# Median bisection: two large count pieces per step in place of four, re-laid scratch buffers in R4, and a new scheduling point between the count sum and its comparison

A Trainium2 kernel in raw Bass, reviewed for correctness before it was run.

## The reference

~~~python
import numpy as np
import jax
import jax.numpy as jnp
def _softmax(x, axis=-1):
    return jax.nn.softmax(x, axis=axis)
def _gelu(x):
    return jax.nn.gelu(x, approximate=True)
def _silu(x):
    return jax.nn.silu(x)
def _sigmoid(x):
    return jax.nn.sigmoid(x)
def _layernorm(x, axis=-1, eps=1e-5):
    m = jnp.mean(x, axis=axis, keepdims=True)
    v = jnp.var(x, axis=axis, keepdims=True)
    return (x - m) / jnp.sqrt(v + eps)
def _scatter_add(tgt, idx, src, axis=0):
    return tgt.at[idx].add(src)
def _segment_sum(src, seg, n):
    return jax.ops.segment_sum(src, seg, n)
kernel_name = 'mk_conv_seq_d2_conv_nchw64_d1e6c0'
def setup_inputs(seed: int = 0):
    np.random.seed(seed)
    _w = jnp.asarray
    def _rec_inputs():
        import jax
        import jax.numpy as jnp
        _gk = jax.random.key(seed)
        x = 0.000266 + 1 * jax.random.normal(jax.random.fold_in(_gk, 1), (16, 64, 128, 128), jnp.float32)
        return x
    x = _rec_inputs()
    def _L0_conv_setup():
        import jax, jax.numpy as jnp
        import numpy as np
        L = 1
        U = 2
        Q = 0.5
        NUMTAPS = 7
        KAISER_BETA = 6.0
        def make_kaiser_filter(fc, numtaps, beta=KAISER_BETA):
            m = np.arange(numtaps) - (numtaps - 1) / 2.0
            h = 2.0 * fc * np.sinc(2.0 * fc * m) * np.kaiser(numtaps, beta)
            h = h / h.sum()
            return h.astype(np.float32)
        def upfirdn2d(x, f, up=1, down=1, padding=0, gain=1.0):
            B, C, H, W = x.shape
            if up > 1:
                x = x.reshape(B, C, H, 1, W, 1)
                x = jnp.pad(x, ((0, 0), (0, 0), (0, 0), (0, up - 1), (0, 0), (0, up - 1)))
                x = x.reshape(B, C, H * up, W * up)
            p = int(padding)
            if p > 0:
                x = jnp.pad(x, ((0, 0), (0, 0), (p, p), (p, p)))
            fk = (f * jnp.asarray(gain, x.dtype) ** 0.5)[::-1].astype(x.dtype)
            k = fk.shape[0]
            Hc, Wc = (x.shape[2], x.shape[3])
            xf = x.reshape(B * C, 1, Hc, Wc)
            xf = jax.lax.conv_general_dilated(xf, fk.reshape(1, 1, 1, k), (1, 1), 'VALID')
            xf = jax.lax.conv_general_dilated(xf, fk.reshape(1, 1, k, 1), (1, 1), 'VALID')
            x = xf.reshape(B, C, xf.shape[2], xf.shape[3])
            if down > 1:
                x = x[:, :, ::down, ::down]
            return x
        key = jax.random.key(seed)
        x = jax.random.normal(key, (16, 64, 128, 128), dtype=jnp.float32)
        fc = 1.0 / (2.0 * L * U)
        lpf = jnp.asarray(make_kaiser_filter(fc, NUMTAPS))
        return {'x': x, 'lpf': lpf}
    _L0_conv_all = _L0_conv_setup()
    _L0_conv_in = {k: v for k, v in _L0_conv_all.items() if k in ('lpf', )}
    del _L0_conv_all
    def _L1_conv_setup():
        import jax, jax.numpy as jnp
        import numpy as np
        from jax import lax
        B, C, H, W = (4, 64, 128, 128)
        NUM_HEADS = 4
        D = C // NUM_HEADS
        SR1, SR2 = (8, 16)
        RED = 4
        EPS = 1e-05
        def _layernorm(x, gamma, beta):
            mu = jnp.mean(x, axis=-1, keepdims=True)
            var = jnp.var(x, axis=-1, keepdims=True)
            return (x - mu) * lax.rsqrt(var + EPS) * gamma + beta
        def _conv(x, w, stride, pad='VALID', groups=1):
            return lax.conv_general_dilated(x, w, (stride, stride), pad, dimension_numbers=('NCHW', 'OIHW', 'NCHW'), feature_group_count=groups)
        def _forward(x, fg_w1, fg_w2, q_w, q_b, sr1_w, sr1_b, ln1_g, ln1_b, kv1_w, kv1_b, sr2_w, sr2_b, ln2_g, ln2_b, kv2_w, kv2_b, dw_w, proj_w, proj_b):
            b, c, h, w = x.shape
            n = h * w
            spec = jnp.fft.rfft2(x, norm='ortho')
            mag = jnp.abs(spec)
            hid = jax.nn.gelu(jnp.einsum('bchw,oc->bohw', mag, fg_w1), approximate=False)
            gate = jax.nn.sigmoid(jnp.einsum('bchw,oc->bohw', hid, fg_w2))
            x_gated = jnp.fft.irfft2(spec * gate, s=(h, w), norm='ortho')
            xf = x + x_gated
            x_flat = xf.reshape(b, c, n).transpose(0, 2, 1)
            q = (x_flat @ q_w + q_b).reshape(b, n, NUM_HEADS, D).transpose(0, 2, 1, 3)
            def kv_path(sr_w, sr_b, ln_g, ln_b, kv_w, kv_b, stride):
                xs = _conv(xf, sr_w, stride) + sr_b[None, :, None, None]
                _, _, hs, ws = xs.shape
                xs_flat = _layernorm(xs.reshape(b, c, hs * ws).transpose(0, 2, 1), ln_g, ln_b)
                kv = xs_flat @ kv_w + kv_b
                k, v = (kv[..., :c], kv[..., c:])
                v_sp = v.transpose(0, 2, 1).reshape(b, c, hs, ws)
                v_sp = _conv(v_sp, dw_w, 1, pad=((1, 1), (1, 1)), groups=c)
                v = v_sp.reshape(b, c, hs * ws).transpose(0, 2, 1)
                return (k, v)
            k1, v1 = kv_path(sr1_w, sr1_b, ln1_g, ln1_b, kv1_w, kv1_b, SR1)
            k2, v2 = kv_path(sr2_w, sr2_b, ln2_g, ln2_b, kv2_w, kv2_b, SR2)
            k = jnp.concatenate([k1, k2], axis=1)
            v = jnp.concatenate([v1, v2], axis=1)
            nk = k.shape[1]
            k = k.reshape(b, nk, NUM_HEADS, D).transpose(0, 2, 1, 3)
            v = v.reshape(b, nk, NUM_HEADS, D).transpose(0, 2, 1, 3)
            scale = D ** (-0.5)
            attn = jax.nn.softmax(jnp.einsum('bhqd,bhkd->bhqk', q, k) * scale, axis=-1)
            out = jnp.einsum('bhqk,bhkd->bhqd', attn, v)
            out = out.transpose(0, 2, 1, 3).reshape(b, n, c)
            out = out @ proj_w + proj_b
            return out.transpose(0, 2, 1).reshape(b, c, h, w) + x
        key = jax.random.key(seed)
        ks = jax.random.split(key, 20)
        g = lambda i, shape, s=0.02: jax.random.normal(ks[i], shape, dtype=jnp.float32) * s
        inp = {'x': jax.random.normal(ks[0], (B, C, H, W), dtype=jnp.float32), 'fg_w1': g(1, (C // RED, C)), 'fg_w2': g(2, (C, C // RED)), 'q_w': g(3, (C, C)), 'q_b': g(4, (C,)), 'sr1_w': g(5, (C, C, SR1, SR1)), 'sr1_b': g(6, (C,)), 'ln1_g': 1.0 + g(7, (C,), 0.1), 'ln1_b': g(8, (C,), 0.1), 'kv1_w': g(9, (C, 2 * C)), 'kv1_b': g(10, (2 * C,)), 'sr2_w': g(11, (C, C, SR2, SR2)), 'sr2_b': g(12, (C,)), 'ln2_g': 1.0 + g(13, (C,), 0.1), 'ln2_b': g(14, (C,), 0.1), 'kv2_w': g(15, (C, 2 * C)), 'kv2_b': g(16, (2 * C,)), 'dw_w': g(17, (C, 1, 3, 3)), 'proj_w': g(18, (C, C)), 'proj_b': g(19, (C,))}
        return inp
    _L1_conv_all = _L1_conv_setup()
    _L1_conv_in = {k: v for k, v in _L1_conv_all.items() if k in ('fg_w1', 'fg_w2', 'q_w', 'q_b', 'sr1_w', 'sr1_b', 'ln1_g', 'ln1_b', 'kv1_w', 'kv1_b', 'sr2_w', 'sr2_b', 'ln2_g', 'ln2_b', 'kv2_w', 'kv2_b', 'dw_w', 'proj_w', 'proj_b', )}
    del _L1_conv_all
    return {
        "x": x,
        "L0_conv_lpf": _L0_conv_in["lpf"],
        "L1_conv_fg_w1": _L1_conv_in["fg_w1"],
        "L1_conv_fg_w2": _L1_conv_in["fg_w2"],
        "L1_conv_q_w": _L1_conv_in["q_w"],
        "L1_conv_q_b": _L1_conv_in["q_b"],
        "L1_conv_sr1_w": _L1_conv_in["sr1_w"],
        "L1_conv_sr1_b": _L1_conv_in["sr1_b"],
        "L1_conv_ln1_g": _L1_conv_in["ln1_g"],
        "L1_conv_ln1_b": _L1_conv_in["ln1_b"],
        "L1_conv_kv1_w": _L1_conv_in["kv1_w"],
        "L1_conv_kv1_b": _L1_conv_in["kv1_b"],
        "L1_conv_sr2_w": _L1_conv_in["sr2_w"],
        "L1_conv_sr2_b": _L1_conv_in["sr2_b"],
        "L1_conv_ln2_g": _L1_conv_in["ln2_g"],
        "L1_conv_ln2_b": _L1_conv_in["ln2_b"],
        "L1_conv_kv2_w": _L1_conv_in["kv2_w"],
        "L1_conv_kv2_b": _L1_conv_in["kv2_b"],
        "L1_conv_dw_w": _L1_conv_in["dw_w"],
        "L1_conv_proj_w": _L1_conv_in["proj_w"],
        "L1_conv_proj_b": _L1_conv_in["proj_b"],
    }
def reference(x, L0_conv_lpf, L1_conv_fg_w1, L1_conv_fg_w2, L1_conv_q_w, L1_conv_q_b, L1_conv_sr1_w, L1_conv_sr1_b, L1_conv_ln1_g, L1_conv_ln1_b, L1_conv_kv1_w, L1_conv_kv1_b, L1_conv_sr2_w, L1_conv_sr2_b, L1_conv_ln2_g, L1_conv_ln2_b, L1_conv_kv2_w, L1_conv_kv2_b, L1_conv_dw_w, L1_conv_proj_w, L1_conv_proj_b):
    import jax
    import jax.numpy as jnp
    def _L0_conv_ref(x, lpf):
        import jax, jax.numpy as jnp
        import numpy as np
        L = 1
        U = 2
        Q = 0.5
        NUMTAPS = 7
        KAISER_BETA = 6.0
        def make_kaiser_filter(fc, numtaps, beta=KAISER_BETA):
            m = np.arange(numtaps) - (numtaps - 1) / 2.0
            h = 2.0 * fc * np.sinc(2.0 * fc * m) * np.kaiser(numtaps, beta)
            h = h / h.sum()
            return h.astype(np.float32)
        def upfirdn2d(x, f, up=1, down=1, padding=0, gain=1.0):
            B, C, H, W = x.shape
            if up > 1:
                x = x.reshape(B, C, H, 1, W, 1)
                x = jnp.pad(x, ((0, 0), (0, 0), (0, 0), (0, up - 1), (0, 0), (0, up - 1)))
                x = x.reshape(B, C, H * up, W * up)
            p = int(padding)
            if p > 0:
                x = jnp.pad(x, ((0, 0), (0, 0), (p, p), (p, p)))
            fk = (f * jnp.asarray(gain, x.dtype) ** 0.5)[::-1].astype(x.dtype)
            k = fk.shape[0]
            Hc, Wc = (x.shape[2], x.shape[3])
            xf = x.reshape(B * C, 1, Hc, Wc)
            xf = jax.lax.conv_general_dilated(xf, fk.reshape(1, 1, 1, k), (1, 1), 'VALID')
            xf = jax.lax.conv_general_dilated(xf, fk.reshape(1, 1, k, 1), (1, 1), 'VALID')
            x = xf.reshape(B, C, xf.shape[2], xf.shape[3])
            if down > 1:
                x = x[:, :, ::down, ::down]
            return x
        B, C, H, W = x.shape
        q_in = jnp.quantile(x.reshape(B, C, -1), Q, axis=-1)
        x = x + jax.nn.relu(-q_in)[:, :, None, None]
        padding = lpf.shape[0] - 1
        y = upfirdn2d(x, lpf, up=U, padding=padding, gain=float(U) ** 2)
        y = jnp.maximum(y, 0.0)
        y = upfirdn2d(y, lpf, down=U, padding=0, gain=1.0)
        return y
    def _L1_conv_ref(x, fg_w1, fg_w2, q_w, q_b, sr1_w, sr1_b, ln1_g, ln1_b, kv1_w, kv1_b, sr2_w, sr2_b, ln2_g, ln2_b, kv2_w, kv2_b, dw_w, proj_w, proj_b):
        import jax, jax.numpy as jnp
        import numpy as np
        from jax import lax
        B, C, H, W = (4, 64, 128, 128)
        NUM_HEADS = 4
        D = C // NUM_HEADS
        SR1, SR2 = (8, 16)
        RED = 4
        EPS = 1e-05
        def _layernorm(x, gamma, beta):
            mu = jnp.mean(x, axis=-1, keepdims=True)
            var = jnp.var(x, axis=-1, keepdims=True)
            return (x - mu) * lax.rsqrt(var + EPS) * gamma + beta
        def _conv(x, w, stride, pad='VALID', groups=1):
            return lax.conv_general_dilated(x, w, (stride, stride), pad, dimension_numbers=('NCHW', 'OIHW', 'NCHW'), feature_group_count=groups)
        def _forward(x, fg_w1, fg_w2, q_w, q_b, sr1_w, sr1_b, ln1_g, ln1_b, kv1_w, kv1_b, sr2_w, sr2_b, ln2_g, ln2_b, kv2_w, kv2_b, dw_w, proj_w, proj_b):
            b, c, h, w = x.shape
            n = h * w
            spec = jnp.fft.rfft2(x, norm='ortho')
            mag = jnp.abs(spec)
            hid = jax.nn.gelu(jnp.einsum('bchw,oc->bohw', mag, fg_w1), approximate=False)
            gate = jax.nn.sigmoid(jnp.einsum('bchw,oc->bohw', hid, fg_w2))
            x_gated = jnp.fft.irfft2(spec * gate, s=(h, w), norm='ortho')
            xf = x + x_gated
            x_flat = xf.reshape(b, c, n).transpose(0, 2, 1)
            q = (x_flat @ q_w + q_b).reshape(b, n, NUM_HEADS, D).transpose(0, 2, 1, 3)
            def kv_path(sr_w, sr_b, ln_g, ln_b, kv_w, kv_b, stride):
                xs = _conv(xf, sr_w, stride) + sr_b[None, :, None, None]
                _, _, hs, ws = xs.shape
                xs_flat = _layernorm(xs.reshape(b, c, hs * ws).transpose(0, 2, 1), ln_g, ln_b)
                kv = xs_flat @ kv_w + kv_b
                k, v = (kv[..., :c], kv[..., c:])
                v_sp = v.transpose(0, 2, 1).reshape(b, c, hs, ws)
                v_sp = _conv(v_sp, dw_w, 1, pad=((1, 1), (1, 1)), groups=c)
                v = v_sp.reshape(b, c, hs * ws).transpose(0, 2, 1)
                return (k, v)
            k1, v1 = kv_path(sr1_w, sr1_b, ln1_g, ln1_b, kv1_w, kv1_b, SR1)
            k2, v2 = kv_path(sr2_w, sr2_b, ln2_g, ln2_b, kv2_w, kv2_b, SR2)
            k = jnp.concatenate([k1, k2], axis=1)
            v = jnp.concatenate([v1, v2], axis=1)
            nk = k.shape[1]
            k = k.reshape(b, nk, NUM_HEADS, D).transpose(0, 2, 1, 3)
            v = v.reshape(b, nk, NUM_HEADS, D).transpose(0, 2, 1, 3)
            scale = D ** (-0.5)
            attn = jax.nn.softmax(jnp.einsum('bhqd,bhkd->bhqk', q, k) * scale, axis=-1)
            out = jnp.einsum('bhqk,bhkd->bhqd', attn, v)
            out = out.transpose(0, 2, 1, 3).reshape(b, n, c)
            out = out @ proj_w + proj_b
            return out.transpose(0, 2, 1).reshape(b, c, h, w) + x
        return _forward(x, fg_w1, fg_w2, q_w, q_b, sr1_w, sr1_b, ln1_g, ln1_b, kv1_w, kv1_b, sr2_w, sr2_b, ln2_g, ln2_b, kv2_w, kv2_b, dw_w, proj_w, proj_b)
    def _gn(v, G=32, eps=1e-5):
        B_, C_, H_, W_ = v.shape
        g = v.reshape(B_, G, C_ // G, H_, W_)
        m = jnp.mean(g, axis=(2, 3, 4), keepdims=True)
        s = jnp.var(g, axis=(2, 3, 4), keepdims=True)
        return ((g - m) / jnp.sqrt(s + eps)).reshape(v.shape)
    def _ln_c(v, eps=1e-6):
        m = jnp.mean(v, axis=1, keepdims=True)
        s = jnp.var(v, axis=1, keepdims=True)
        return (v - m) / jnp.sqrt(s + eps)
    def _ln_t(v, eps=1e-5):
        m = jnp.mean(v, axis=-1, keepdims=True)
        s = jnp.var(v, axis=-1, keepdims=True)
        return (v - m) / jnp.sqrt(s + eps)
    def _to_tokens(v):
        B_, C_, H_, W_ = v.shape
        return v.reshape(B_, C_, H_ * W_).transpose(0, 2, 1)
    def _from_tokens(t, like):
        B_, C_, H_, W_ = like.shape
        return t.transpose(0, 2, 1).reshape(B_, C_, H_, W_)
    x = _L0_conv_ref(x, L0_conv_lpf)
    x = _L1_conv_ref(x, L1_conv_fg_w1, L1_conv_fg_w2, L1_conv_q_w, L1_conv_q_b, L1_conv_sr1_w, L1_conv_sr1_b, L1_conv_ln1_g, L1_conv_ln1_b, L1_conv_kv1_w, L1_conv_kv1_b, L1_conv_sr2_w, L1_conv_sr2_b, L1_conv_ln2_g, L1_conv_ln2_b, L1_conv_kv2_w, L1_conv_kv2_b, L1_conv_dw_w, L1_conv_proj_w, L1_conv_proj_b)
    return x
_drawn_inputs = setup_inputs
def setup_inputs(seed=0):
    import zlib
    import numpy as np
    out = dict(_drawn_inputs(seed))
    spreads = {}
    factors = {'L1_conv_fg_w1': 8.0,
     'L1_conv_fg_w2': 8.0,
     'L1_conv_q_w': 8.0,
     'L1_conv_q_b': 8.0,
     'L1_conv_sr1_w': 8.0,
     'L1_conv_sr1_b': 8.0,
     'L1_conv_ln1_g': 8.0,
     'L1_conv_ln1_b': 8.0,
     'L1_conv_kv1_w': 8.0,
     'L1_conv_kv1_b': 8.0,
     'L1_conv_sr2_w': 8.0,
     'L1_conv_sr2_b': 35.538,
     'L1_conv_ln2_g': 8.0,
     'L1_conv_ln2_b': 8.0,
     'L1_conv_kv2_w': 8.0,
     'L1_conv_kv2_b': 24.511,
     'L1_conv_dw_w': 8.0,
     'L1_conv_proj_w': 8.0,
     'L1_conv_proj_b': 8.0}
    for name, (base, spread) in spreads.items():
        noise = np.random.default_rng([zlib.crc32(name.encode()), seed]).standard_normal(out[name].shape)
        drawn = base * np.exp(spread * noise) if base else spread * noise
        out[name] = jnp.asarray(drawn.astype(out[name].dtype))
    for name, factor in factors.items():
        out[name] = (out[name] * factor).astype(out[name].dtype)
    return out
~~~

## The kernel before

This version passed the check below.

Parts that the change does not touch are left out, as marked.

~~~python
from contextlib import ExitStack
import numpy as np
import concourse.bass as bass
from concourse import mybir
F32 = mybir.dt.float32
BF16 = mybir.dt.bfloat16
ALU = mybir.AluOpType
ACT = mybir.ActivationFunctionType
AX = mybir.AxisListType
B, C, S = 16, 64, 128
NPIX = S * S
HALF = NPIX // 2
RANK = NPIX // 2
KH = 65
CK = 87
STEPS = 26
DC, AC = 896, 1152
REMW = np.array([61, 62, 63, 64, 65, 66, 125, 126, 127])
REMY = np.array([128, 129, 130, 131, 132, 256, 257, 258, 259, 260])
BIG = 1.0e30
SMALL = {}
_off = 0
for _n, _w in (("ident", 128), ("pair", 128), ("ones64", 64), ("cdft", 128), ("sdft", 128), ("nsdft", 128),
               ("fdft", 128), ("edft", 128), ("phalf", 128),
               ("ut", 261), ("dt", 384), ("d0", 64), ("d1", 64), ("ur", 80), ("w1", 32), ("w2", 128), ("qw", 128), ("qb", 1),
               ("sr1b", 1), ("sr2b", 1), ("ln1g", 1), ("ln1b", 1), ("ln2g", 1), ("ln2b", 1),
               ("kv1w", 128), ("kv2w", 128), ("k1b", 1), ("v1b", 1), ("k2b", 1), ("v2b", 1),
               ("dw", 9), ("pw", 128)):
    SMALL[_n] = (_off, _w)
    _off += _w
NSMALL = _off
class Queue:
    def __init__(self, sem):
        self.sem, self.count, self.ops, self.seen = sem, 0, [], {}
    def wait(self, *tokens):
        for t in tokens:
            if t is not None and self.seen.get(t[0], 0) < t[1]:
                self.seen[t[0]] = t[1]
                self.ops.append(lambda e, t=t: e.wait_ge(t[0], t[1]))
    def do(self, fn, *tokens, inc=True):
        self.wait(*tokens)
        if not inc:
            self.ops.append(fn)
            return None
        self.count += 1
        self.ops.append(lambda e: fn(e).then_inc(self.sem, 1))
        return (self.sem, self.count)
    def dma(self, sem, n, out, in_, *tokens):
        self.wait(*tokens)
        self.ops.append(lambda e: e.dma_start(out, in_).then_inc(sem, 16))
        return (sem, 16 * n)
    def run(self, e):
        for op in self.ops:
            op(e)
def program(nc, x, lev, msel, xh, small, sr1w, sr2w, restw, out, nb=B):
    ctx = ExitStack()
    with ctx:
        def sb(name, shape, dt=F32):
            return ctx.enter_context(nc.sbuf_tensor(name, shape, dt))
        def sem(name):
            return ctx.enter_context(nc.semaphore(name))
        cst = sb("cst", [128, NSMALL])
        sr1_s = sb("sr1_s", [128, 32, 64])
        sr2_s = sb("sr2_s", [128, 128, 64])
        R1 = sb("R1", [128, 10240])
        R2 = sb("R2", [128, 8448])
        Z = sb("Z", [128, C, S])
        R4 = sb("R4", [128, 8448])
        W = sb("Wk", [128, 3072])
        st = sb("st", [128, 64])
        sB = sb("sB", [128, C])
        ones = sb("ones", [64, 128])
        row = sb("row", [1, 128])
        selk = sb("selk", [64, 3, 4, 96], BF16)
        KST = sb("KST", [104, 4, 320], BF16)
        identb = sb("identb", [128, 128], BF16)
        ps = ctx.enter_context(nc.psum_tensor("ps", [128, 8, 512], F32))
        def c(name, rows=128):
            o, w = SMALL[name]
            return cst[0:rows, o:o + w]
        xc = R1[:, 0:HALF]
        junk = R4[:, 0:512].bitcast(BF16)
        junka = R4[:, 600:600 + AC // 2].bitcast(BF16)
        tmp = R4[:, 1200:3248]
        dg = R4[0:64, 3300:3364]
        XH = R2[:, 0:C * S].rearrange("p (c w) -> p c w", c=C)
        RE = R1[:, 0:C * KH].rearrange("p (c k) -> p c k", c=C)
        IM = R1[:, C * KH:2 * C * KH].rearrange("p (c k) -> p c k", c=C)
        MAG = R4[:, 0:66 * C].rearrange("p (k c) -> p k c", c=C)
        GATE = R4[:, 66 * C:132 * C].rearrange("p (k c) -> p k c", c=C)
        MAGT = R2[:, 0:33 * 128]
        HID = R2[0:32, 33 * 128:66 * 128]
        XF = R2[:, 0:S * C].rearrange("p (w c) -> p w c", c=C)
        XFT = R4[:, 0:64 * S].rearrange("p (v h) -> p v h", h=S)
        PB = R1[:, :].rearrange("p (b k n) -> p b k n", b=2, k=10)
        T1 = [W[:, 261 * i:261 * i + 261] for i in range(2)]
        Y = [W[:, 522 + 522 * i:1044 + 522 * i].rearrange("p (j n) -> p j n", j=2) for i in range(2)]
        VT = [W[:, 1566 + 261 * i:1827 + 261 * i] for i in range(2)]
        YR = [W[0:80, 2088 + 261 * i:2349 + 261 * i] for i in range(2)]
        T1R = W[0:72, 2610:2871]
        dr = R4[0:80, 7296:8320].rearrange("p (k n) -> p k n", k=8)
        XR = [W[:, 2872 + 72 * i:2944 + 72 * i].rearrange("p (g w) -> p g w", g=8) for i in range(2)]
        V = [R4[0:CK, 4224 + 1536 * i:5760 + 1536 * i].rearrange("p (i g n) -> p i g n", i=3, g=4) for i in range(2)]
        S1 = [W[:, 512 * i:512 * i + 512].rearrange("p (g k) -> p g k", g=4) for i in range(2)]
        SQR = [W[:, 1024 + 260 * i:1284 + 260 * i].rearrange("p (g k) -> p g k", g=4) for i in range(2)]
        SQI = [W[:, 1544 + 260 * i:1804 + 260 * i].rearrange("p (g k) -> p g k", g=4) for i in range(2)]
        A1 = [W[:, 512 * i:512 * i + 512].rearrange("p (g k) -> p g k", g=4) for i in range(2)]
        A2 = [W[:, 1024 + 512 * i:1536 + 512 * i].rearrange("p (g k) -> p g k", g=4) for i in range(2)]
        RR = [W[:, 2048 + 512 * i:2560 + 512 * i] for i in range(2)]
        XS, XQ, XN, KK = (R2[0:64, 320 * i:320 * i + 320] for i in range(4))
        VS = R2[0:64, 1280:1664]
        KS = R2[0:64, 1664:2144].bitcast(BF16).rearrange("p (l k) -> p l k", l=3)
        VX = R2[:, 2944:3328].rearrange("p (b k) -> p b k", b=12)
        XP = R2[:, 2944:3264]
        VP1 = R2[0:64, 2144:2468].rearrange("p (a b) -> p a b", a=18)
        VP2 = R2[0:64, 2468:2568].rearrange("p (a b) -> p a b", a=10)
        QL = R2[:, 3328:4352].bitcast(BF16)
        QH = sr1_s[:, 0:16, :].rearrange("p a b -> p (a b)").bitcast(BF16)
        QM = sr1_s[:, 16:32, :].rearrange("p a b -> p (a b)").bitcast(BF16)
        QS = [sr2_s[0:104, 64 * i:64 * i + 64, :].rearrange("p a b -> p (a b)").bitcast(BF16)
              .rearrange("p (h n) -> p h n", h=4) for i in range(2)]
        QS.append(R2[0:104, 4352:8448].bitcast(BF16).rearrange("p (h n) -> p h n", h=4))
        MX = [R2[:, 2576 + 16 * i:2592 + 16 * i].rearrange("p (a b) -> p a b", a=4) for i in range(2)]
        M8 = [R2[:, 2608 + 16 * i:2624 + 16 * i].bitcast(BF16).rearrange("p (a b c) -> p a b c", a=4, c=2)
              for i in range(2)]
        RD = [R2[:, 2640 + 16 * i:2656 + 16 * i].rearrange("p (a b) -> p a b", a=4) for i in range(2)]
        RX = [R2[:, 512 * i:512 * i + 512] for i in range(2)]
        MR = [W[0:8, 2560 + 256 * i:2816 + 256 * i].bitcast(BF16) for i in range(2)]
        OR = [W[:, 512 * i:512 * i + 512] for i in range(2)]
        ON = W[:, 1024:1536]
        RS = [W[:, 1536 + 512 * i:2048 + 512 * i] for i in range(2)]
        s_c, s_xc, s_out, s_init = sem("s_c"), sem("s_xc"), sem("s_out"), sem("s_init")
        s_xh = [sem(f"s_xh{i}") for i in range(8)]
        s_w1, s_w2, s_dr = sem("s_w1"), sem("s_w2"), sem("s_dr")
        s_qs = [sem(f"s_qs{i}") for i in range(3)]
        s_m = [sem(f"s_m{i}") for i in range(2)]
        sems = [sem("s_pe"), sem("s_act"), sem("s_dve"), sem("s_pool")]
        def queues():
            return [Queue(x) for x in sems] + [Queue(None)]
        def load_next(sp, it, *after):
            xr = x[bass.ds(it, 1), :, :].rearrange("a c (t n) -> (a t) c n", t=2)
            for t in range(2):
                tok = sp.dma(s_xc, t + 1, xc[64 * t:64 * t + 64, :], xr[t, :, :], *after)
            return tok
        def median(pe, act, dve, pool, t_xc, bank, bk, after):
            lo, cnt, g, mid, hi = st[:, 0:1], st[:, 1:9], st[:, 9:10], st[:, 10:11], st[:, 11:12]
            pm, other, hs = st[:, 12:14], st[:, 14:16], st[:, 16:16 + STEPS + 1]
            mm = st[:, 44:48]
            P0 = lambda n, rows=128: ps[0:rows, bank, 508:508 + n]
            for i in range(2):
                m1 = st[:, 50 + 4 * i:54 + 4 * i]
                for k in range(4):
                    a = dve.do(lambda e, i=i, k=k, m1=m1: e.tensor_reduce(m1[:, k:k + 1], xc[:, 2048 * k:2048 * k + 2048],
                                                                   axis=AX.X, op=(ALU.max, ALU.min)[i]), t_xc)
                    yield
                a = dve.do(lambda e, i=i, m1=m1: e.tensor_reduce(pm[:, i:i + 1], m1, axis=AX.X, op=(ALU.max, ALU.min)[i]), a)
            sw = pe.do(lambda e: e.matmul(P0(2), lhsT=c("pair"), rhs=pm, start=True, stop=True), a, bk[0])
            a = dve.do(lambda e: e.tensor_tensor(other, P0(2), pm, ALU.subtract), sw)
            bk[0] = free = a
            a1 = dve.do(lambda e: e.tensor_tensor(hi, other[:, 0:1], pm[:, 0:1], ALU.max), a)
            a2 = dve.do(lambda e: e.tensor_tensor(lo, other[:, 1:2], pm[:, 1:2], ALU.min))
            a = dve.do(lambda e: e.tensor_tensor(hs[:, 0:1], hi, lo, ALU.subtract), a1, a2)
            for k in range(STEPS):
                a = dve.do(lambda e, k=k: e.tensor_scalar(hs[:, k + 1:k + 2], hs[:, k:k + 1], 0.5, None, ALU.mult), a)
            s_ = None
            for k in range(STEPS):
                b = dve.do(lambda e, k=k: e.tensor_tensor(mid, lo, hs[:, k + 1:k + 2], ALU.add), a, a2)
                for i in range(4):
                    o = i * (DC + AC)
                    a = dve.do(lambda e, i=i, o=o: e.tensor_scalar(junk[:, 0:DC], xc[:, o:o + DC], mid, None, ALU.is_le, ALU.add,
                                                                   accum_out=cnt[:, i:i + 1]), b, t_xc, after, free, a)
                    s_ = act.do(lambda e, i=i, o=o: e.activation(junka, xc[:, o + DC:o + DC + AC], ACT.Sign, bias=mid,
                                                                 scale=-1.0, accum_out=cnt[:, 4 + i:5 + i]),
                                b, t_xc, after, free, s_)
                    yield
                for i in range(8):
                    free = p = pe.do(lambda e, i=i: e.matmul(P0(1), lhsT=c("pair" if i < 4 else "phalf"),
                                                             rhs=cnt[:, i:i + 1], start=i == 0, stop=i == 7),
                                     a, s_, bk[0], inc=i == 7)
                a = bk[0] = dve.do(lambda e: e.tensor_scalar(g, P0(1), float(RANK - 4 * AC), None, ALU.is_lt), p)
                a = dve.do(lambda e, k=k: e.scalar_tensor_tensor(lo, g, hs[:, k + 1:k + 2], lo, ALU.mult, ALU.add), a)
            b = dve.do(lambda e: e.tensor_tensor(hi, lo, hs[:, STEPS:STEPS + 1], ALU.add), a)
            for i in range(8):
                a = dve.do(lambda e, i=i: e.tensor_scalar(junk[:, 0:1024], xc[:, 1024 * i:1024 * i + 1024], hi, None,
                                                          ALU.is_le, ALU.add, accum_out=cnt[:, i:i + 1]), b, free, a)
                yield
            for i in range(8):
                free = p = pe.do(lambda e, i=i: e.matmul(P0(1), lhsT=c("pair"), rhs=cnt[:, i:i + 1], start=i == 0,
                                                         stop=i == 7), a, bk[0], inc=i == 7)
            a = bk[0] = dve.do(lambda e: e.tensor_scalar(g, P0(1), float(RANK) + 0.5, None, ALU.is_ge), p)
            a = None
            for i in range(4):
                xs = xc[:, 2048 * i:2048 * i + 2048]
                a = dve.do(lambda e, xs=xs: e.tensor_scalar(tmp, xs, hi, BIG, ALU.is_le, ALU.mult), b, a)
                a = pool.do(lambda e, xs=xs: e.tensor_tensor(tmp, tmp, xs, ALU.add), a)
                yield
                yield
                a = dve.do(lambda e, i=i: e.tensor_reduce(mm[:, i:i + 1], tmp, axis=AX.X, op=ALU.min), a)
                yield
            a = dve.do(lambda e: e.tensor_reduce(pm[:, 0:1], mm, axis=AX.X, op=ALU.min), a)
            sw = pe.do(lambda e: e.transpose(ps[0:1, bank, 384:512], pm[:, 0:1], c("ident")), a, bk[0])
            a = bk[0] = dve.do(lambda e: e.tensor_copy(row[:, :], ps[0:1, bank, 384:512]), sw)
            a = dve.do(lambda e: e.tensor_tensor(row[:, 0:64], row[:, 0:64], row[:, 64:128], ALU.min), a)
            yield
            sw = pe.do(lambda e: e.matmul(P0(1, 64), lhsT=row[0:1, 0:64], rhs=ones[0:1, 0:1], start=True, stop=True),
                       a, bk[0])
            v2, q = st[0:64, 48:49], st[0:64, 49:50]
            a = bk[0] = dve.do(lambda e: e.tensor_tensor(v2, P0(1, 64), hi[0:64], ALU.subtract), sw)
            a = dve.do(lambda e: e.tensor_scalar(g[0:64], g[0:64], -0.5, 0.5, ALU.mult, ALU.add), a)
            a = dve.do(lambda e: e.tensor_tensor(v2, v2, g[0:64], ALU.mult), a)
            a = dve.do(lambda e: e.tensor_tensor(q, v2, hi[0:64], ALU.add), a)
            a = dve.do(lambda e: e.tensor_scalar(q, q, -1.0, 0.0, ALU.mult, ALU.max), a)
            a = dve.do(lambda e: e.tensor_scalar(dg, c("ident", 64)[:, 0:64], q, None, ALU.mult), a)
            yield
            p = pe.do(lambda e: e.matmul(ps[:, bank, 448:512], lhsT=ones[:, :], rhs=dg, start=True, stop=True), a, bk[0])
            bk[0] = dve.do(lambda e: e.tensor_copy(sB[:, :], ps[:, bank, 448:512]), p)
            done.append(bk[0])
        done = []
        def loop(it):
            ob = out[bass.ds(it, 1), :, :]
            xr = xh[bass.ds(it, 1), :, :].rearrange("a h n -> (a h) n")
            t_xh = [sp.dma(s_xh[k], 1, R2[:, 1024 * k:1024 * k + 1024], xr[:, 1024 * k:1024 * k + 1024]) for k in range(8)]
            t_dr = sp.dma(s_dr, 1, R4[0:80, 7296:8320], restw)
            t_xc = load_next(sp, it)
            t_w1 = sp.dma(s_w1, 1, sr1_s[:, :, :], sr1w)
            t_w2 = sp.dma(s_w2, 1, sr2_s[:, :, :], sr2w)
            add = []
            for k in range(8):
                add.append(pool.do(lambda e, k=k: e.tensor_tensor(
                    XH[:, 8 * k:8 * k + 8, :], XH[:, 8 * k:8 * k + 8, :],
                    sB[:, 8 * k:8 * k + 8].unsqueeze(2).to_broadcast([128, 8, 128]), ALU.add), t_xh[k]))
            t_sb = None
            ut, dt = c("ut"), c("dt", CK).rearrange("p (j n) -> p j n", j=3)
# ... lines 234 to 238 left out
            done.clear()
            med = median(pe, act, dve, pool, t_xc, 7, bk7, add[7])
            def rest_in(r):
                k = r % 2
                for w0, w1, o in ((61, 67, 0), (125, 128, 6)):
                    tX[r] = pool.do(lambda e, w0=w0, w1=w1, o=o: e.tensor_copy(
                        XR[k][:, :, o:o + w1 - w0], XH[:, 8 * r:8 * r + 8, w0:w1]), add[r], tR.get(r - 2))
            def rest_up(r):
                p = pe.do(lambda e: e.matmul(ps[0:72, 7, 0:261], lhsT=XR[r % 2].rearrange("p g w -> p (g w)"), rhs=ut,
                                             start=True, stop=True), tX[r], bk7[0])
                bk7[0] = tR[r] = dve.do(lambda e: e.tensor_copy(T1R, ps[0:72, 7, 0:261]), p, tR.get(r - 1))
            def rest_up2(r):
                p = pe.do(lambda e: e.matmul(ps[0:80, 7, 0:261], lhsT=c("ur", 72), rhs=T1R, start=True, stop=True),
                          tR[r], bk7[0])
                bk7[0] = tR[r] = act.do(lambda e: e.activation(YR[r % 2], ps[0:80, 7, 0:261], ACT.Relu, scale=4.0),
                                        p, freeYR[r % 2])
            for n in range(C + 5):
# ... lines 256 to 260 left out
                if n < C:
                    p = pe.do(lambda e, n=n: e.matmul(ps[:, 0, 0:261], lhsT=XH[:, n, :], rhs=ut,
                                                      start=True, stop=True), add[n // 8], fA)
                    tA[n] = fA = act.do(lambda e, n=n: e.activation(T1[n % 2], ps[:, 0, 0:261], ACT.Copy),
                                        p, freeT[n % 2])
                m = n - 1
                if 0 <= m < C:
# ... lines 268 to 270 left out
                    for j in range(2):
                        p = pe.do(lambda e, j=j, k=k: e.matmul(ps[:, 1 + j, 0:261], lhsT=ut[:, 128 * j:128 * j + 128],
                                                               rhs=T1[k], start=True, stop=True), tA[m], fB, inc=j == 1)
                    freeT[k] = p
                    tB[m] = fB = act.do(lambda e, k=k: e.activation(Y[k], ps[:, 1:3, 0:261], ACT.Relu, scale=4.0),
                                        p, freeY[k])
                    if m % 8 == 0:
                        rest_up2(m // 8)
                m = n - 2
                if 0 <= m < C:
                    k, r = m % 2, m // 8
                    for j in range(2):
                        o = slice(64 * j, 64 * j + 64)
                        pe.do(lambda e, k=k, j=j, o=o: e.matmul(ps[o, 3 + k, 0:261], lhsT=c(f"d{j}"), rhs=Y[k][:, j, :],
                                                                start=True, stop=False), tB[m], tR[r], t_dr, fC[k], inc=False)
                    for j in range(2):
                        o = slice(64 * j, 64 * j + 64)
                        p = pe.do(lambda e, k=k, m=m, r=r, o=o: e.matmul(ps[o, 3 + k, 0:261], lhsT=dr[:, m % 8, o], rhs=YR[r % 2],
                                                                         start=False, stop=True), inc=j == 1)
                    freeY[k] = p
                    if m % 8 == 7:
# ... lines 292 to 294 left out
                if 0 <= m < C:
                    k, vb = m % 2, (m // 4) % 2
                    for i in range(3):
                        p = pe.do(lambda e, i=i, k=k: e.transpose(ps[0:CK, 5, 128 * i:128 * i + 128],
                                                                  VT[k][:, CK * i:CK * i + CK], c("ident")),
                                  tC[m], fT, inc=i == 2)
                    freeVT[k] = p
                    tV[m] = fT = dve.do(lambda e, m=m, vb=vb: e.tensor_copy(
                        V[vb][:, :, m % 4, :], ps[0:CK, 5, 0:384].rearrange("p (i n) -> p i n", i=3)), p, freeV[vb])
                m = n - 4
                if 0 <= m < C and m % 4 == 3:
                    gq, vb = m // 4, (m // 4) % 2
                    for i in range(3):
                        p = pe.do(lambda e, i=i, vb=vb: e.matmul(ps[:, 6, :], lhsT=dt[:, i, :], rhs=V[vb][:, i, :, :],
                                                                 start=i == 0, stop=i == 2), tV[m], fD, inc=i == 2)
                    freeV[vb] = p
                    tZ[gq] = fD = dve.do(lambda e, gq=gq: e.tensor_copy(
# ... lines 312 to 321 left out
            for n in range(17):
                if n < 16:
                    k = n % 2
                    for i in range(4):
                        p = pe.do(lambda e, n=n, i=i, k=k: e.matmul(
                            ps[:, k, 128 * i:128 * i + 128], lhsT=Z[:, 4 * n + i, :], rhs=c("fdft"),
                            start=True, stop=True), tZ[n], f1[k], inc=i == 3)
                    tS[n] = f1[k] = dve.do(lambda e, k=k: e.tensor_copy(
                        S1[k], ps[:, k, :].rearrange("p (g k) -> p g k", g=4)), p, freeS[k], freeT[0], freeT[1], freeY[0], freeY[1], freeVT[0], freeVT[1])
                m = n - 1
                if m >= 0:
# ... lines 333 to 335 left out
                    pe.do(lambda e, k=k, pr=pr: e.matmul(pr, lhsT=c("cdft"), rhs=S1[k][:, :, 0:65],
                                                         start=True, stop=False), tS[m], fr[k], fi[k], inc=False)
                    p1 = pe.do(lambda e, k=k, pr=pr: e.matmul(pr[:, :, 1:64], lhsT=c("sdft"), rhs=S1[k][:, :, 65:128],
                                                              start=False, stop=True))
                    pe.do(lambda e, k=k, pi=pi: e.matmul(pi, lhsT=c("nsdft"), rhs=S1[k][:, :, 0:65],
                                                         start=True, stop=False), inc=False)
                    p2 = pe.do(lambda e, k=k, pi=pi: e.matmul(pi[:, :, 1:64], lhsT=c("cdft"), rhs=S1[k][:, :, 65:128],
                                                              start=False, stop=True))
# ... lines 344 to 351 left out
                    tM = freeQ[k] = pool.do(lambda e, m=m, k=k: e.tensor_tensor(
                        MAG[:, 0:65, 4 * m:4 * m + 4].rearrange("p k g -> p g k"), SQR[k], SQI[k], ALU.add), q1, a, done[0])
            mz = dve.do(lambda e: e.memset(MAG[:, 65:66, :], 0.0), done[0])
            tq = act.do(lambda e: e.activation(MAG[:, 0:65, :], MAG[:, 0:65, :], ACT.Sqrt), tM)
            bk = [lC, lD]
            tT = []
            for grp in range(9):
                k = grp % 2
                np_ = 4 if grp < 8 else 1
                for i in range(np_):
                    p = pe.do(lambda e, grp=grp, i=i, k=k: e.transpose(
                        ps[:, 6 + k, 128 * i:128 * i + 128],
                        MAG[:, 2 * (4 * grp + i):2 * (4 * grp + i) + 2, :].rearrange("p k c -> p (k c)"),
                        c("ident")), tq, mz, bk[k], inc=i == np_ - 1)
                bk[k] = dve.do(lambda e, grp=grp, np_=np_, k=k: e.tensor_copy(
                    MAGT[:, 512 * grp:512 * grp + 128 * np_], ps[:, 6 + k, 0:128 * np_]), p, add[7], freeT[0], freeT[1], tX[7])
                tT.append(bk[k])
            lT = bk
            bk = [f1[0], f1[1]]
            tH = []
            for grp in range(9):
                k, w = grp % 2, 512 if grp < 8 else 128
                p = pe.do(lambda e, grp=grp, k=k, w=w: e.matmul(ps[0:32, k, 0:w], lhsT=c("w1"),
                                                                rhs=MAGT[:, 512 * grp:512 * grp + w],
# ... lines 376 to 382 left out
            for grp in range(9):
                k, np_ = grp % 2, 4 if grp < 8 else 1
                for i in range(np_):
                    pp = 4 * grp + i
                    p = pe.do(lambda e, pp=pp, i=i, k=k: e.matmul(
                        ps[:, 2 + k, 128 * i:128 * i + 128], lhsT=HID[:, 128 * pp:128 * pp + 128], rhs=c("w2", 32),
                        start=True, stop=True), tH[grp], bk[k], inc=i == np_ - 1)
                tG = bk[k] = act.do(lambda e, grp=grp, np_=np_, k=k: e.activation(
                    GATE[:, 8 * grp:8 * grp + 2 * np_, :].rearrange("p k c -> p (k c)"),
# ... lines 392 to 398 left out
            for n in range(18):
# ... lines 400 to 411 left out
                if 0 <= m < 16:
                    k = m % 2
                    for i in range(4):
                        o = ps[:, k, 128 * i:128 * i + 128]
                        pe.do(lambda e, o=o, i=i, k=k: e.matmul(o, lhsT=A1[k][:, i, :], rhs=c("cdft"),
                                                                start=True, stop=False), *tP[m], bI[k], inc=False)
                        p = pe.do(lambda e, o=o, i=i, k=k: e.matmul(o, lhsT=A2[k][:, i, :], rhs=c("sdft"),
                                                                    start=False, stop=True), inc=i == 3)
                    freeA[k] = p
                    tRR[m] = bI[k] = act.do(lambda e, k=k: e.activation(RR[k], ps[:, k, :], ACT.Copy), p, freeR[k])
                m = n - 2
                if 0 <= m:
# ... lines 424 to 427 left out
                    tX[m] = bJ[k] = dve.do(lambda e, m=m, k=k: e.tensor_tensor(
                        XF[:, :, 4 * m:4 * m + 4].rearrange("p w g -> p g w"),
                        ps[:, 2 + k, :].rearrange("p (g w) -> p g w", g=4), Z[:, 4 * m:4 * m + 4, :], ALU.add), p)
            lJ, lI = bJ, bI
            bk = [lT[0], lT[1]]
            tF = []
            pT = []
            for grp in range(16):
                k = grp % 2
                for i in range(4):
                    v = 4 * grp + i
                    p = pe.do(lambda e, v=v, i=i, k=k: e.transpose(
                        ps[:, 6 + k, 128 * i:128 * i + 128], XF[:, 2 * v:2 * v + 2, :].rearrange("p w c -> p (w c)"),
                        c("ident")), tX[15], bk[k], inc=i == 3)
                o = XFT[:, 4 * grp:4 * grp + 4, :]
                src = ps[:, 6 + k, :].rearrange("p (v h) -> p v h", h=S)
                if k:
                    bk[k] = act.do(lambda e, o=o, src=src: e.activation(o, src, ACT.Copy), p, a2, a4, tX[15])
                else:
                    bk[k] = dve.do(lambda e, o=o, src=src: e.tensor_copy(o, src), p, a2, a4, tX[15])
                tF.append(bk[k])
            lF = bk
            for n in range(32):
                i, j, r = n // 4, n % 4, 64 * (n % 2)
                p1 = pe.do(lambda e, n=n, i=i, j=j, r=r: e.matmul(
                    ps[r:r + 64, 0, 0:256].rearrange("p (a b) -> p a b", a=16), lhsT=sr1_s[:, n, :],
                    rhs=XFT[:, j::4, i::8], start=n < 2, stop=n >= 30), *lF, lI[0], t_w1, inc=n == 31)
            for n in range(128):
                i, j, r = n // 8, n % 8, 64 * (n % 2)
                p2 = pe.do(lambda e, n=n, i=i, j=j, r=r: e.matmul(
                    ps[r:r + 64, 1, 0:64].rearrange("p (a b) -> p a b", a=8), lhsT=sr2_s[:, n, :],
                    rhs=XFT[:, j::8, i::16], start=n < 2, stop=n >= 126), lI[1], t_w2, inc=n == 127)
            vz = dve.do(lambda e: e.memset(R2[0:64, 2144:2568], 0.0), *lF)
            a1 = act.do(lambda e: e.activation(XP[:, 0:256], ps[:, 0, 0:256], ACT.Copy), p1, *lF)
            a = dve.do(lambda e: e.tensor_copy(XP[:, 256:320], ps[:, 1, 0:64]), p2)
            p = pe.do(lambda e: e.matmul(ps[0:64, 2, 0:320], lhsT=c("pair")[:, 0:64], rhs=XP, start=True, stop=True),
                      a, a1, lJ[0])
            dve.do(lambda e: e.tensor_scalar(XS[:, 0:256], ps[0:64, 2, 0:256], c("sr1b", 64), None, ALU.add), p)
            a = dve.do(lambda e: e.tensor_scalar(XS[:, 256:320], ps[0:64, 2, 256:320], c("sr2b", 64), None, ALU.add))
            p = pe.do(lambda e: e.matmul(ps[0:64, 0, 0:320], lhsT=c("ones64", 64), rhs=XS[:, :], start=True, stop=True), a)
            a = dve.do(lambda e: e.tensor_tensor(XS[:, :], XS[:, :], ps[0:64, 0, 0:320], ALU.subtract), p)
            a = dve.do(lambda e: e.tensor_tensor(XQ[:, :], XS[:, :], XS[:, :], ALU.mult), a)
            p = pe.do(lambda e: e.matmul(ps[0:64, 1, 0:320], lhsT=c("ones64", 64), rhs=XQ[:, :], start=True, stop=True), a)
            a = dve.do(lambda e: e.tensor_scalar(XQ[:, :], ps[0:64, 1, 0:320], 1e-5, None, ALU.add), p)
            a = act.do(lambda e: e.activation(XQ[:, :], XQ[:, :], ACT.Sqrt), a)
            a = dve.do(lambda e: e.reciprocal(XQ[:, :], XQ[:, :]), a)
            a = dve.do(lambda e: e.tensor_tensor(XN[:, :], XS[:, :], XQ[:, :], ALU.mult), a)
            segs = ((0, 256, "1", VP1, 16), (256, 320, "2", VP2, 8))
            for s0, s1, n, vp, w in segs:
                b = dve.do(lambda e, s0=s0, s1=s1, n=n: e.tensor_scalar(
                    XN[:, s0:s1], XN[:, s0:s1], c(f"ln{n}g", 64), c(f"ln{n}b", 64), ALU.mult, ALU.add), a)
            for i, (s0, s1, n, vp, w) in enumerate(segs):
                o, _ = SMALL[f"kv{n}w"]
# ... lines 481 to 484 left out
                dve.do(lambda e, s0=s0, s1=s1, n=n, i=i: e.tensor_scalar(
                    KK[:, s0:s1], ps[0:64, 4 * i, s0:s1], c(f"k{n}b", 64), 0.25, ALU.add, ALU.mult), p)
                a = dve.do(lambda e, s0=s0, s1=s1, n=n, vp=vp, w=w, i=i: e.tensor_scalar(
                    vp[:, 1:w + 1, 1:w + 1], ps[0:64, 4 * i + 1, s0:s1].rearrange("p (a b) -> p a b", a=w),
                    c(f"v{n}b", 64), None, ALU.add), vz)
                dst = VS[:, 0:256] if n == "1" else VS[:, 256:320]
                dst = dst.rearrange("p (a b) -> p a b", a=w)
                o9, _ = SMALL["dw"]
                for tap in range(9):
# ... lines 494 to 496 left out
                    if tap == 0:
                        a = dve.do(lambda e, dst=dst, win=win, sc=sc: e.tensor_scalar(dst, win, sc, None, ALU.mult), a)
                    else:
                        a = dve.do(lambda e, dst=dst, win=win, sc=sc: e.scalar_tensor_tensor(
                            dst, win, sc, dst, ALU.mult, ALU.add), a)
            av = dve.do(lambda e: e.tensor_copy(VS[:, 320:384], VS[:, 256:320]), a)
            a = dve.do(lambda e: e.tensor_copy(KS[:, 0, :], KK), av)
# ... lines 504 to 508 left out
            for h in range(4):
                for l in range(3):
                    p = pe.do(lambda e, h=h, l=l: e.matmul(ps[0:96, h % 2, 0:320], lhsT=selk[:, l, h, :],
                                                           rhs=KS[:, l, :], start=l == 0, stop=l == 2),
                              a, fK[h % 2], inc=l == 2)
                tK = fK[h % 2] = act.do(lambda e, h=h: e.activation(KST[0:96, h, :], ps[0:96, h % 2, 0:320], ACT.Copy), p)
            for i in range(3):
                p = pe.do(lambda e, i=i: e.transpose(ps[:, 2, 64 * i:64 * i + 64], VS[:, 128 * i:128 * i + 128],
                                                     c("ident", 64)[:, 0:64]), av, lJ[0], inc=i == 2)
            a0 = [dve.do(lambda e: e.memset(VX[:, 0:8, 16:32], 1.0)), dve.do(lambda e: e.memset(VX[:, 8:12, :], 0.0)),
                  dve.do(lambda e: e.memset(VX[:, 0:8, 0:16], 0.0))]
# ... lines 520 to 528 left out
            NU = 8
# ... lines 530 to 536 left out
            def stage(g, j):
# ... lines 538 to 545 left out
                a = b6 = dve.do(lambda e: e.scalar_tensor_tensor(r, ps[:, 6, :], c("qb"), QH[:, o:o + 512],
                                                                 ALU.add, ALU.subtract), a, freeRS[j % 2])
                a = pool.do(lambda e: e.tensor_copy(QM[:, o:o + 512], r), a, *gone)
                freeRS[j % 2] = pool.do(lambda e: e.tensor_tensor(QL[:, o:o + 512], r, QM[:, o:o + 512], ALU.subtract), a)
# ... lines 550 to 560 left out
            def maxima(u, s4, i):
                t = 4 * u + s4
                k, h0, blk_, bq = t % 2, 2 * (i % 2), i // 2, i % 2
                for r in range(2):
                    q = QS[u % 3][0:96, h0 + r, 512 * s4 + 128 * blk_:512 * s4 + 128 * blk_ + 128]
                    p = pe.do(lambda e, q=q, r=r: e.matmul(ps[:, 2 + 2 * bq + r, 0:320], lhsT=q, rhs=KST[0:96, h0 + r, :],
                                                           start=True, stop=True),
                              tL[u][0], tK, bM[bq], inc=r == 1)
                bM[bq] = dve.do(lambda e: e.tensor_reduce(MX[k][:, blk_, h0:h0 + 2],
                                                          ps[:, 2 + 2 * bq:4 + 2 * bq, 0:320], axis=AX.X, op=ALU.max), p)
            def lay_max(u, s4):
# ... lines 572 to 577 left out
                for i in range(4):
                    p = pe.do(lambda e, i=i: e.transpose(pb[0:8, 128 * i:128 * i + 128],
                                                         M8[k][:, i, :, :].rearrange("p a b -> p (a b)"), identb[:, :]),
                              a, b6, inc=i == 3)
                freeM8[k] = p
                a = b6 = act.do(lambda e: e.activation(MR[k], pb[0:8, :], ACT.Copy), p, tN.get(t - 2))
# ... lines 584 to 587 left out
            def scores(t, w):
                u, s4, k, g2 = t // 4, t % 4, t % 2, w % 2
                if w < 8:
                    h, c0 = w // 2, 128 * (w % 2)
                    p = pe.do(lambda e: e.matmul(ps[:, g2, :], lhsT=KST[:, h, c0:c0 + 128],
                                                 rhs=QS[u % 3][:, h, 512 * s4:512 * s4 + 512], start=True, stop=True),
                              tN[t], tL[u][0], bS[g2])
                else:
                    for r in range(2):
                        h = 2 * (w - 8) + r
                        p = pe.do(lambda e, h=h, r=r: e.matmul(
                            ps[64 * r:64 * r + 64, g2, :], lhsT=KST[:, h, 256:320],
                            rhs=QS[u % 3][:, h, 512 * s4:512 * s4 + 512], start=True, stop=True), bS[g2], inc=r == 1)
                if w == 9:
                    freeU[u] = p
                tE[t] = bS[g2] = act.do(lambda e: e.activation(PB[:, k, w, :], ps[:, g2, :], ACT.Exp),
                                        p, freeP[k], done[0])
            def weigh(t, i):
                nonlocal b7
                k = t % 2
                for h in range(4):
                    src = 2 * h + i if i < 2 else 8 + h // 2
                    p = pe.do(lambda e, h=h, src=src: e.matmul(
                        ps[32 * h:32 * h + 32, 7, :], lhsT=VX[:, 4 * i + h, :], rhs=PB[:, k, src, :],
# ... lines 612 to 657 left out
            NT = 4 * NU
# ... lines 659 to 728 left out
def host_layout(inp):
# ... lines 730 to 779 left out
    put("qb", np.tile(g["q_b"], 2).reshape(128, 1))
# ... lines 781 to 801 left out
def kernel(**inputs):
# ... lines 803 to 806 left out
    args = [nc.dram_tensor(k, a.shape, F32, kind="ExternalInput").ap() for k, a in arrays.items()]
    args.append(nc.dram_tensor("out_dram", (B, S, C * S), F32, kind="ExternalOutput").ap())
# ... lines 809 to 812 left out
~~~

## The change

The bisection for each channel's median is to spend less on fixed instruction costs. Each step now counts `xc` in two pieces of 4096 columns, 1792 on the vector engine and 2304 on the scalar engine, and sums four partial counts with four matmuls. `junk`, `junka` and `tmp` are laid out again in R4 to hold the longer pieces. A `yield` after the matmuls lets the convolution pipeline issue work while the cross-partition sum completes, so that the vector engine does not stand idle before `g`.

~~~diff
--- before.py
+++ after.py
@@ -13,9 +13,9 @@
 RANK = NPIX // 2
 KH = 65
 CK = 87
 STEPS = 26
-DC, AC = 896, 1152
+DC, AC, NP = 1792, 2304, 2
 REMW = np.array([61, 62, 63, 64, 65, 66, 125, 126, 127])
 REMY = np.array([128, 129, 130, 131, 132, 256, 257, 258, 259, 260])
 BIG = 1.0e30
 SMALL = {}
@@ -78,11 +78,11 @@
         def c(name, rows=128):
             o, w = SMALL[name]
             return cst[0:rows, o:o + w]
         xc = R1[:, 0:HALF]
-        junk = R4[:, 0:512].bitcast(BF16)
-        junka = R4[:, 600:600 + AC // 2].bitcast(BF16)
-        tmp = R4[:, 1200:3248]
+        junk = R4[:, 0:DC // 2].bitcast(BF16)
+        junka = R4[:, 1024:1024 + AC // 2].bitcast(BF16)
+        tmp = R4[:, 0:2048]
         dg = R4[0:64, 3300:3364]
         XH = R2[:, 0:C * S].rearrange("p (c w) -> p c w", c=C)
         RE = R1[:, 0:C * KH].rearrange("p (c k) -> p c k", c=C)
         IM = R1[:, C * KH:2 * C * KH].rearrange("p (c k) -> p c k", c=C)
@@ -164,21 +164,22 @@
                 a = dve.do(lambda e, k=k: e.tensor_scalar(hs[:, k + 1:k + 2], hs[:, k:k + 1], 0.5, None, ALU.mult), a)
             s_ = None
             for k in range(STEPS):
                 b = dve.do(lambda e, k=k: e.tensor_tensor(mid, lo, hs[:, k + 1:k + 2], ALU.add), a, a2)
-                for i in range(4):
+                for i in range(NP):
                     o = i * (DC + AC)
-                    a = dve.do(lambda e, i=i, o=o: e.tensor_scalar(junk[:, 0:DC], xc[:, o:o + DC], mid, None, ALU.is_le, ALU.add,
+                    a = dve.do(lambda e, i=i, o=o: e.tensor_scalar(junk, xc[:, o:o + DC], mid, None, ALU.is_le, ALU.add,
                                                                    accum_out=cnt[:, i:i + 1]), b, t_xc, after, free, a)
                     s_ = act.do(lambda e, i=i, o=o: e.activation(junka, xc[:, o + DC:o + DC + AC], ACT.Sign, bias=mid,
-                                                                 scale=-1.0, accum_out=cnt[:, 4 + i:5 + i]),
+                                                                 scale=-1.0, accum_out=cnt[:, NP + i:NP + i + 1]),
                                 b, t_xc, after, free, s_)
                     yield
-                for i in range(8):
-                    free = p = pe.do(lambda e, i=i: e.matmul(P0(1), lhsT=c("pair" if i < 4 else "phalf"),
-                                                             rhs=cnt[:, i:i + 1], start=i == 0, stop=i == 7),
-                                     a, s_, bk[0], inc=i == 7)
-                a = bk[0] = dve.do(lambda e: e.tensor_scalar(g, P0(1), float(RANK - 4 * AC), None, ALU.is_lt), p)
+                for i in range(2 * NP):
+                    free = p = pe.do(lambda e, i=i: e.matmul(P0(1), lhsT=c("pair" if i < NP else "phalf"),
+                                                             rhs=cnt[:, i:i + 1], start=i == 0, stop=i == 2 * NP - 1),
+                                     a, s_, bk[0], inc=i == 2 * NP - 1)
+                yield
+                a = bk[0] = dve.do(lambda e: e.tensor_scalar(g, P0(1), float(RANK - NP * AC), None, ALU.is_lt), p)
                 a = dve.do(lambda e, k=k: e.scalar_tensor_tensor(lo, g, hs[:, k + 1:k + 2], lo, ALU.mult, ALU.add), a)
             b = dve.do(lambda e: e.tensor_tensor(hi, lo, hs[:, STEPS:STEPS + 1], ALU.add), a)
             for i in range(8):
                 a = dve.do(lambda e, i=i: e.tensor_scalar(junk[:, 0:1024], xc[:, 1024 * i:1024 * i + 1024], hi, None,
~~~

## The check

The check is the build for the chip, then a run in the instruction-level simulator with its race detector on. The run must end, and the outputs must be finite and agree with the reference within bounds. The ways it can end:

A. it passes
B. a data race: two accesses to the same memory (SBUF, PSUM or DRAM) that nothing orders, a PSUM bank conflict among them
C. a semaphore race: a wait that different increments can meet, or an increment or clear that is not ordered with a wait and can change what the wait sees
D. deadlock or hang: instructions wait on each other for ever, whether the build finds the cycle, the simulator stops, or the run times out
E. NaN or inf turns up in an output or on the way
F. wrong values: finite, but they differ from the reference by more than the check allows
G. a read of memory that was never written or still holds another tile's data, or an access out of bounds
H. the build refuses the kernel: no space, an operand or instruction that the hardware rules do not allow, or a check of the builder such as low-precision accumulation
I. the chip stops the program with an error

## The review, before the run

**Piece arithmetic.** `NP * (DC + AC)` is 2 × 4096 = 8192, which is `HALF`, so every column is counted once. The threshold term `NP * AC` is 4608, the same as 4 × 1152. Columns 0 and 1 of `cnt` take "pair" and columns 2 and 3 take "phalf". The start and stop flags fall on i = 0 and i = 3. Safe.

**Scratch sizes.** `junk` is R4 columns 0:896, or 1792 bf16. `junka` is 1024:2176, or 2304 bf16. The final count uses `junk[:, 0:1024]`, which fits. `dg` (3300), `V` (4224 on) and `dr` (7296 on) stay clear.

**`tmp` now overlaps both scratch buffers.** The last Sign token `s_` and the last count token `a` are waited on by the PE matmuls. The DVE waits for their `p` before `g`, and the `tmp` writes follow in DVE order. The final hi-count writes to `junk` pass through a second PE round trip in the same way. Ordered.

**`cnt` and `mid` reuse.** Counts wait on `free`. `mid` is rewritten only after `g`, which follows both engines' reads. Safe.

**MAG over R4.** Its writers wait on `done[0]`, which follows all median work.

**Number of yields.** The total was 8 + 104 + 8 + 12 + 2 = 134 and is now 8 + 78 + 8 + 12 + 2 = 108. The generator finishes earlier, so `done[0]` exists in time. Every wait names a token already emitted, so no deadlock appears.

**Bank 7, the place that deserves the least trust.** The median shares it with `rest_up` and `rest_up2` through the single token `bk7[0]`. Previously no `yield` stood between a PE write to this bank and the read that publishes the new token. The new `yield` stands exactly there: the matmuls into `P0(1)` are issued, but `bk[0]` still names the older reader. Code issued in the gap believes the bank is free.

The old total suggests two advances per trip of the `C + 5` loop (138 calls for 135 needed). Counting calls from 0, the gap opens after calls 10, 13, ..., 85, which are 1 modulo 3. `rest_up2` runs every eight trips, or 16 calls, and 16 is 1 modulo 3. Wherever the calls sit in the body, some `rest_up2` between r = 1 and r = 5 therefore lands in an open gap. With both calls at the top of the body, the hits are n = 9 (call 19) and n = 33 (call 67).

At n = 9 the PE sums into column 508 and the generator yields.
- `rest_up`, if it falls in the gap, is harmless. Its DVE copy waits for its own matmul, and `g` follows on the DVE.
- `rest_up2` writes `ps[0:80, 7, 0:261]`, and the ScalarE reads it into `YR` with Relu.
- The DVE then runs `g`, reading column 508 on all partitions and waiting only on the median's own `p`.

Intervening DVE copies wait on later PE work, so they probably order the PE write before `g`. Nothing visible orders the Relu read against `g`: those copies' tokens do not depend on this ACT instruction. Two engines thus access bank 7, partitions 0 to 79, without an order. The Trainium skill's "PSUM — Partial Sum Buffer" page counts ScalarE and VectorE reads of one bank and quadrant as a collision, even at disjoint columns.

`bk[0] = g` then also discards the Relu token. The next median matmul is still covered, because it waits on a later `s_`.

**Values.** Column 508 is untouched by writes to 0:261, and a start flag clears written-bits rather than data. Finite wrong values are unlikely.

**Remaining doubt.** The lines that advance `med` are not shown, and the detector might disregard pairs of reads.

Chances: A 0.29, B 0.62, C 0.01, D 0.01, E 0.01, F 0.03, G 0.01, H 0.01, I 0.01.

Forecast: B.

## The result

The version failed with a data race.

~~~text
PsumBankConflict: PSUM bank conflict (core 0): DVE READ(ps) and the earlier Activation READ(ps) both use PSUM bank 7, partitions 0-31, and nothing orders them: the earlier instruction is Activation instruction #135 and engine DVE is only synchronized with Activation instructions through #132. Two engines may not access one 2048-byte PSUM bank within the same 32-partition quadrant at the same time, reads included and whether or not their bytes overlap (here partitions 0-79 on Activation and 0-127 on DVE): the bank is one single-ported RAM per partition and the hardware does not arbitrate. On trn2 the NEFF runs to completion and NRT reports TRAINIUM_NC_ERROR_TYPE_PSUM_COLLISION (NRT_EXEC_COMPLETED_WITH_ERR, code 1004), a colliding read can return corrupted data and a colliding Activation or DVE write is mostly dropped; measured for every pairing of a PE write, an Activation read or write and a DVE read or write in one block, clean across quadrants and across banks. Order the two with a semaphore wait, or put them on different banks. (neuron-cc's scheduler fences such pairs, in a pass concourse does not run; Tile serializes the accesses to each PSUM bank.)
Prior Instruction I-1822 : ACT Activation wait:S[s_pe]>=124 out=[dt.float32@Wk_set+2349:[[3072, 80], [1, 261]]] in=[dt.float32@ps_set+3584:[[4096, 80], [1, 261]], 0, 4, 0] func=ActivationFunctionType.Relu  update:S[s_act]++1
Current Instruction I-3405 : DVE TensorScalarPtr out=[dt.float32@st_set+9:[[64, 128], [1, 1]]] in=[dt.float32@ps_set+4092:[[4096, 128], [1, 1]], 3584] op0=AluOpType.is_lt reverse0=False op1=AluOpType.bypass reverse1=False apply_transpose=False is_tensor_scalar_addr=False is_scalar_tensor_tensor=False is_tensor_tensor_scan=False negate_second_output=False  update:S[s_dve]++1
~~~

## The repair

A later version passed the same check. Against the failing version:

~~~diff
--- before.py
+++ after.py
@@ -171,20 +171,21 @@
                                                                    accum_out=cnt[:, i:i + 1]), b, t_xc, after, free, a)
                     s_ = act.do(lambda e, i=i, o=o: e.activation(junka, xc[:, o + DC:o + DC + AC], ACT.Sign, bias=mid,
                                                                  scale=-1.0, accum_out=cnt[:, NP + i:NP + i + 1]),
                                 b, t_xc, after, free, s_)
                     yield
                 for i in range(2 * NP):
                     free = p = pe.do(lambda e, i=i: e.matmul(P0(1), lhsT=c("pair" if i < NP else "phalf"),
                                                              rhs=cnt[:, i:i + 1], start=i == 0, stop=i == 2 * NP - 1),
                                      a, s_, bk[0], inc=i == 2 * NP - 1)
+                bk[0] = p
                 yield
-                a = bk[0] = dve.do(lambda e: e.tensor_scalar(g, P0(1), float(RANK - NP * AC), None, ALU.is_lt), p)
+                a = bk[0] = dve.do(lambda e: e.tensor_scalar(g, P0(1), float(RANK - NP * AC), None, ALU.is_lt), p, bk[0])
                 a = dve.do(lambda e, k=k: e.scalar_tensor_tensor(lo, g, hs[:, k + 1:k + 2], lo, ALU.mult, ALU.add), a)
             b = dve.do(lambda e: e.tensor_tensor(hi, lo, hs[:, STEPS:STEPS + 1], ALU.add), a)
             for i in range(8):
                 a = dve.do(lambda e, i=i: e.tensor_scalar(junk[:, 0:1024], xc[:, 1024 * i:1024 * i + 1024], hi, None,
                                                           ALU.is_le, ALU.add, accum_out=cnt[:, i:i + 1]), b, free, a)
                 yield
             for i in range(8):
                 free = p = pe.do(lambda e, i=i: e.matmul(P0(1), lhsT=c("pair"), rhs=cnt[:, i:i + 1], start=i == 0,
                                                          stop=i == 7), a, bk[0], inc=i == 7)
~~~

## Why

**The lines.** Inside the bisection step the change puts a `yield` between the matmuls that sum `cnt` into `P0(1)` and the read `a = bk[0] = dve.do(... g, P0(1) ..., ALU.is_lt), p)`. Bank 7 is shared through one token. `bk` in `median` is `bk7` in `loop`, and each user waits on it before writing the bank, then replaces it with its own read.

At the new `yield` that protocol is half done. The PE has been given a write, but `bk[0]` still names an older reader.

**Order of emission in the failing case.**
1. The median emits its matmuls, takes `p`, and yields.
2. `rest_up2` emits its matmul into `ps[0:80, 7, 0:261]`, waiting on `tR[r]` and `bk7[0]`, both by then the DVE copy of `rest_up`. It then emits the ScalarE Relu that reads the bank, and sets `bk7[0]` to that Relu.
3. The median resumes and emits the read for `g`, waiting only on `p`. It overwrites `bk[0]` without having waited on the Relu.

So nothing makes the DVE wait for the Relu. Before the change no code could run between the two emissions. A later `rest_up2` matmul then waited on `g`, and its Relu came after.

**The message fits.**
- The Relu reads `ps` at 3584 = 7 × 512, over 80 partitions. It writes `Wk` at 2349 = 2088 + 261, which is `YR[1]`, so r is odd.
- The DVE instruction writes `st` column 9, which is `g`. It reads 4092 = 3584 + 508, and its immediate 3584 is `RANK - NP * AC` = 8192 − 4608.
- It carries no wait, which fits `Queue.wait` dropping `p` because the DVE had already waited on a later PE count.

**Which trip.** If the PE semaphore starts at 0, the printed PE increments up to the `rest_up2` of r = 3 (n = 25) are 26 + 25 + 23 + 22 + 5 = 101 for the pipeline and 4 for `rest_up2`. With 4 from `rest_up` and 1 + 14 from the median, the total is the 124 of the Relu's wait. The same count for r = 1 (n = 9) gives about 42. The number of `rest_up` calls and of median advances by then rests on left-out lines, so r = 3 is likely, not proven.

**The repair.** The extra token in `..., p, bk[0])` supplies the missing order. It is evaluated after the `yield`, so it holds whatever the gap left there, here the Relu. `g` waits on the Relu's semaphore, and by overwriting `bk[0]` it now passes on an order that includes the Relu. That is a real order between the two reads, so it cures the fault and does not merely hide it.

If only `rest_up` fell in the gap, its DVE copy already precedes `g` in the DVE's queue. The PE writes in the gap precede the reads that consume them, so they are covered too.

`bk[0] = p` makes a matmul in the gap wait on the median's own matmul. Both are PE instructions, and matmuls complete in issue order. This line does not supply the missing order between ScalarE and VectorE, and for the reported pair it looks unnecessary. The passing run had both lines, so it does not show whether the token alone suffices. That, and removing the `yield`, are not run.

The piece sizes and the moved `junk`, `junka` and `tmp` are not the cause of this conflict. Neither is `NP`, though it sets the calls per step and so which trips meet the gap.

## On a chip

Harm is possible: the PSUM page says that a ScalarE read and a VectorE read of one bank and quadrant at the same time raise a collision error (status 1004), even at disjoint columns, and that colliding reads mostly get wrong data. A wrong `g` would misdirect the bisection, and a wrong `YR` would enter the convolution. The run shows only that the two reads are unordered, not that they would overlap in time.

## The review in hindsight

The review was right in letter and cause. The deciding step was to ask what `bk[0]` names at the new `yield`: "the matmuls into `P0(1)` are issued, but `bk[0]` still names the older reader". It then separated the harmless `rest_up`, whose reader is the DVE itself, from `rest_up2`, whose reader is ScalarE. The tool named a Relu of `rest_up2` and the read of `g`.

The arithmetic that a `rest_up2` must land in a gap holds for any placement of the calls, given the two advances per trip that it marks as suggested. Its worked example, n = 9 with both calls at the top, is probably not the reported instance. The PE count of 124 fits r = 3 at n = 25. The review gave the example as conditional, and the lines that settle it are left out, so this is no real flaw.

## What to carry to other kernels

When a yield or any other scheduling point is added to a hand-synchronised generator, check what every shared token names at that point. A resource that has been written but whose new reader is not yet published looks free to the code that runs in the gap. After resuming, wait on the current token and not only on the one saved before, and check that code in the gap cannot overwrite the bytes still to be read. For PSUM apply this to the whole bank and quadrant, and to two reads on different engines as well.
